# A change to a kernel

A Trainium2 kernel in raw Bass. Each change is traced through the code before it is run; then its result is given, and at the end why.

## The inputs

From the reference program:

~~~python
kernel_name = 'mk_decoder_preln_d2_seqx_r4_38a69a'
~~~

The reference program's inputs, by name, type and shape:

~~~text
x: float32 [8, 256, 256]
ctx_768: float32 [8, 256, 192]
L0_attn_Wq: float32 [4, 256, 256]
L0_attn_bq: float32 [4, 256]
L0_attn_Wk: float32 [4, 256, 256]
L0_attn_bk: float32 [4, 256]
L0_attn_Wv: float32 [4, 256, 256]
L0_attn_bv: float32 [4, 256]
L0_attn_Wo: float32 [4, 256, 256]
L0_attn_bo: float32 [4, 256]
L0_attn_W1: float32 [4, 256, 1024]
L0_attn_b1: float32 [4, 1024]
L0_attn_W2: float32 [4, 1024, 256]
L0_attn_b2: float32 [4, 256]
L0_attn_g1: float32 [4, 256]
L0_attn_be1: float32 [4, 256]
L0_attn_g2: float32 [4, 256]
L0_attn_be2: float32 [4, 256]
L0_attn_gf: float32 [256]
L0_attn_bef: float32 [256]
L0_xattn_Wv: float32 [128, 256]
L0_xattn_bv: float32 [128]
L0_xattn_Wt: float32 [128, 192]
L0_xattn_bt: float32 [128]
L0_ffn_gate_w: float32 [256, 8]
L0_ffn_w0: float32 [256, 256]
L0_ffn_b0: float32 [256]
L0_ffn_w1: float32 [256, 256]
L0_ffn_b1: float32 [256]
L1_attn_in_proj_w: float32 [1024, 256]
L1_attn_in_proj_b: float32 [1024]
L1_attn_conv_w: float32 [512, 1, 4]
L1_attn_conv_b: float32 [512]
L1_attn_x_proj_w: float32 [96, 512]
L1_attn_dt_proj_w: float32 [512, 64]
L1_attn_dt_proj_b: float32 [512]
L1_attn_out_proj_w: float32 [256, 512]
L1_attn_out_proj_b: float32 [256]
L1_attn_A_log: float32 [512, 16]
L1_attn_D: float32 [512]
L1_xattn_Wq: float32 [256, 512]
L1_xattn_Wk: float32 [192, 512]
L1_xattn_Wv: float32 [192, 512]
L1_xattn_Wo: float32 [512, 256]
L1_xattn_bo: float32 [256]
L1_ffn_Wr: float32 [256, 8]
L1_ffn_br: float32 [8]
L1_ffn_W1: float32 [8, 256, 1024]
L1_ffn_b1: float32 [8, 1024]
L1_ffn_W2: float32 [8, 1024, 256]
L1_ffn_b2: float32 [8, 256]
~~~

## The kernel

This version passes the check below. Parts that the changes do not touch are left out, as marked.

~~~python
import numpy as np
import concourse.bass as bass
from concourse import mybir
from contextlib import ExitStack
F32 = mybir.dt.float32
BF16 = mybir.dt.bfloat16
I32 = mybir.dt.int32
I16 = mybir.dt.int16
ALU = mybir.AluOpType
ACT = mybir.ActivationFunctionType
AX = mybir.AxisListType.X
P = 128
B, S, D = 8, 256, 256
N = B * S
NT = N // P
KC = D // P
PAIRS = B // 2
TT = 4
W = TT * P
L, H, HD, FF = 4, 16, 16, 1024
FM = FF // P
# ... lines 22 to 26 left out
IC = DI // P
NG = 2
UNITS = NS // NG * IC
QH, QD = 8, 64
QI = QH * QD
QC = QI // P
NE, EF, CAP = 8, 1024, N * 2 // 8
# ... lines 34 to 38 left out
SCALE = QD ** -0.5
# ... lines 40 to 46 stand in the diff
VALUE_COPIES = (0, 1, 6, 8)
LAST_SLOTS = (9, 12, 15, 18, 21, 24, 27, 30)
HEAD = "AAAAAAVVAAVVVVVAA"
HEAD_A, HEAD_V = HEAD.count("A"), HEAD.count("V")
LATE, LATE_X = 10, 2
# ... lines 52 to 56 left out
C_ALL = C_LOWER + NE * NE
# ... lines 58 to 73 left out
class Steps:
    def __init__(self, eng, sem):
        self.eng, self.sem, self.base, self.n = eng, sem, 0, 0
    def loop(self, it, per):
        self.enter()
        self.per = per
        self.at(it * per)
    def enter(self):
        self.start = self.base + self.n
    def at(self, done):
        self.base, self.n = self.start + done, 0
    def end_loop(self, times):
        assert self.n == self.per, (self.n, self.per)
        self.base, self.n = self.start + times * self.per, 0
    def mark(self, ins):
        self.n += 1
        ins.then_inc(self.sem, 1)
        return self.base + self.n
    def passed(self, count):
        self.eng.wait_ge(self.sem, count)
    def after(self, ins):
        self.passed(self.mark(ins))
    def apart(self, ins):
        self.n += 1
        ins.then_inc(self.sem, 1)
        hold(self.eng, self.sem, self.base + self.n)
def hold(eng, sem, value):
    eng.wait_ge(sem, value)
    eng.sem_inc(HELD[0], 1)
# ... lines 103 to 126 left out
        self.lone, self.score, self.tr, self.rows, self.out, self.av = lone, score, tr, out[0], out[1], av
class Arena:
    def __init__(self, tile, at):
        self.tile, self.at, self.top = tile, at, at
# ... lines 131 to 139 left out
def decoder(nc, t, out):
    ctx = ExitStack()
    def sem(name):
        return ctx.enter_context(nc.semaphore(name))
    ts = bass.ts
# ... lines 145 to 147 left out
    xst = keep(NT, D)
    hst = keep(NT, D)
    const = keep(C_ALL)
    stats, mv, ve, rstd = keep(TT, 6), keep(TT, 2), keep(TT), keep(TT)
# ... lines 152 to 158 left out
    wq, wk, wv, wo = a(KC, D), a(KC, D), a(KC, D), a(KC, D)
    qf, kf, kE, kO = a(KC, W), a(KC, W), a(KC, W), a(KC, W)
    hT = a(KC, W)
    vecs = a(7, D)
    w1, w2 = a(KC, FF), a(FM, D)
    qkb, qkb1 = a(2 * KC), a(2 * KC)
    b1 = a(FM)
# ... lines 166 to 170 left out
    reach, rden = expq[:, 0:KC, :], expq[:, KC:2 * KC, :]
# ... lines 172 to 188 left out
    r_gf, r_bef, r_out, r_xo = (rows2[:, i * D:(i + 1) * D] for i in range(4))
# ... lines 190 to 203 left out
        first = 0 if p is None else PAIRS - 2
# ... lines 205 to 209 left out
    zs, xs, dt, dtx = a(IC, W), a(IC, W), a(IC, W), a(IC, W)
    dtr_bc, more = a(W), a(W)
# ... lines 212 to 214 left out
    late = a.at
    Bs, Cs = zip(*((a(NG, W), a(NG, W)) for _ in range(2)))
    units_at = a.at
    dA, uh = [a(NG, W) for _ in range(2)], [a(NG, W) for _ in range(2)]
    dA.append(a(NG, W))
    uh.append(uh_2)
# ... lines 221 to 229 stand in the diff
    ctxN = a(W)
    a_top = a.at
    assert layers_top <= ctxN_at
    a = Arena(const, C_BD)
# ... lines 234 to 238 left out
    cnt, sel, top = a(NT, NE), a(NT, NE), [a(NT, NE) for _ in range(2)]
    picked, before, rank = a(NT, NE), a(NT, NE), a(NT, NE)
    lt, rk, base, over = ([a(NT) for _ in range(2)] for _ in range(4))
    tags = [a(NT, 2) for _ in range(2)]
# ... lines 243 to 248 stand in the diff
    b1e, b2e = [a(EF // P) for _ in range(2)], [a(D) for _ in range(2)]
    xg, xgT, gTe, ye = [a(TT, D) for _ in range(2)], a(KC, W), a(EF // P, W), [a(TT, D) for _ in range(2)]
    assert a.at <= ARENA, a.at
    rows_to = nc.dram_tensor("rows_to_experts", (NE * CAP, D), F32, kind="Internal").ap()
    bc_rows = nc.dram_tensor("bc_rows", (BC, W), F32, kind="Internal").ap()
    tags_to = nc.dram_tensor("tags_to_experts", (NE * CAP, 2), F32, kind="Internal").ap()
    pa = [ctx.enter_context(nc.psum_tensor(f"pa{i}", [P, 512], F32)) for i in range(4)]
    pt = [ctx.enter_context(nc.psum_tensor(f"pt{i}", [P, 512], F32)) for i in range(2)]
    po = [ctx.enter_context(nc.psum_tensor(f"po{i}", [P, 512], F32)) for i in range(2)]
# ... lines 258 to 260 left out
    def cross_banks(p, n):
        if p is None and n is None:
            return CrossBanks(True, lone_score, lone_tr, (lone_out, lone_out), (bank_av, pa[1]))
        return CrossBanks(False, (bank_score, bank_score), (bank_tr, bank_tr), (bank_tr, bank_score), (bank_av, bank_av))
# ... lines 265 to 274 stand in the diff
    ytr_done, ytr_out = sem("ytr_done"), sem("ytr_out")
# ... lines 276 to 279 left out
    reach_ready, den_done, den_out = sem("reach_ready"), sem("den_done"), sem("den_out")
    wo_done, r1_ready, y_ready, yb_ready = sem("wo_done"), sem("r1_ready"), sem("y_ready"), sem("yb_ready")
    up_done, gelu_ready, down_done, down_out = sem("up_done"), sem("gelu_ready"), sem("down_done"), sem("down_out")
    zero_ready, zeroed = sem("zero_ready"), sem("zeroed")
# ... lines 284 to 290 stand in the diff
    v2_done, v2_out = sem("v2_done"), sem("v2_out")
    proj_added = sem("proj_added")
    in_done, in_out, conv_ready, xs_ready, xp_done, xp_out = (
        sem(n) for n in ("in_done", "in_out", "conv_ready", "xs_ready", "xp_done", "xp_out"))
# ... lines 295 to 297 left out
        sem(n) for n in ("da_ready", "scan_done", "hc_ready", "ysum_done", "yg_ready", "proj_done"))
    s2_done, nm_ready, pexp_ready = (sem(n) for n in ("s2_done", "nm_ready", "pexp_ready"))
    pT_done, pT_out, av2_done, at2_ready, wo2_done = (sem(n) for n in ("pT_done", "pT_out", "av2_done", "at2_ready", "wo2_done"))
    route_done, wo2_out = sem("route_done"), sem("wo2_out")
# ... lines 302 to 313 stand in the diff
    LAST = L * PAIRS
# ... lines 315 to 317 left out
    W2_IN, CROSS_W_IN = 16 * 13, 16 * 6
    GROUPS = PAIRS + 4 * L * PAIRS + PAIRS
    def row(i, n):
        return vecs[:, i, :].unsqueeze(1).broadcast_to([P, n, D])
    def two(tile, s):
        return tile[:, 2 * s:2 * s + 2, :]
# ... lines 324 to 337 stand in the diff
            after(kf_ready, KC)
            sp.dma_start(qkb, t["qk_bias"][l]).then_inc(qkv_w_in, 16)
            after(vaug_ready, 2)
            after(xb_ready, 1)
            sp.dma_start(vecs[:, V_BV:V_G1, :], t["rows"][l, V_BV:V_G1].partition_broadcast(P)).then_inc(bvo_in, 16)
            after(wo_done, 2)
            sp.dma_start(wo, t["L0_attn_Wo"][l].rearrange("(k p) n -> p k n", p=P)).then_inc(wo_in, 16)
            after(y_ready, 2)
            sp.dma_start(vecs[:, V_G1:V_B2, :], t["rows"][l, V_G1:V_B2].partition_broadcast(P)).then_inc(ln1_in, 16)
            after(gelu_ready, FM)
            sp.dma_start(w1, t["L0_attn_W1"][l].rearrange("(k p) n -> p k n", p=P)).then_inc(w1_in, 16)
# ... lines 349 to 358 stand in the diff
        sp.dma_start(tags_to, t["tags"]).then_inc(tags_set, 16)
        for dst, name in ((w_sv, "sim_wv"), (w_gate, "gate"), (w_pair, "pair_w"), (w_in, "ssm_in"), (w_xp, "ssm_xp"),
                          (w_out, "ssm_out"), (w_r, "L1_ffn_Wr")):
            sp.dma_start(dst, t[name].rearrange("(k p) n -> p k n", p=P)).then_inc(w_in_2, 16)
        sp.dma_start(w_st[:, 0, :], t["sim_wt"][0:P, :]).then_inc(w_in_2, 16)
        sp.dma_start(w_st[DTR:P, 1, :], t["sim_wt"][P:CT, :]).then_inc(w_in_2, 16)
        for dst, name in ((w_dt, "ssm_dt"), (cols, "cols"), (acol, "a_log")):
# ... lines 366 to 372 stand in the diff
        context(0, ctxN, ctxN_more, ctxn_in)
        sp.wait_ge(h_ready, LAYERS_DONE)
        for dst, name in ((w_q, "L1_xattn_Wq"), (w_o, "L1_xattn_Wo")):
            sp.dma_start(dst, t[name].rearrange("(k p) n -> p k n", p=P)).then_inc(w_cross_in, 16)
        for dst, name in ((w_k, "L1_xattn_Wk"), (w_v, "L1_xattn_Wv")):
# ... lines 378 to 402 left out
        def expert_weights(e, j):
            sp.dma_start(w1e[j], t["L1_ffn_W1"][e].rearrange("(k p) n -> p k n", p=P)).then_inc(we_in[j], 16)
            sp.dma_start(b1e[j], t["b1e_cols"][e]).then_inc(we_in[j], 16)
            sp.dma_start(w2e[j], t["L1_ffn_W2"][e].rearrange("(m p) n -> p m n", p=P)).then_inc(we_in[j], 16)
            sp.dma_start(b2e[j], t["L1_ffn_b2"][e].partition_broadcast(P)).then_inc(we_in[j], 16)
        def expert_rows(e, j):
# ... lines 409 to 415 stand in the diff
            expert_weights(j, j)
        sp.dma_start(out[N:N + CAP, :].rearrange("(t p) d -> p t d", p=P), xst[:, 0:TT, :]).then_inc(out_done, 16)
# ... lines 418 to 432 left out
    def _(pool):
        step = Steps(pool, pool_step)
        def deviations(n, c, k):
            hold(pool, var_ready, n)
            step.apart(nc.gpsimd.tensor_scalar(ve[:, c:c + k], mv[:, c:c + k, 1], LN_EPS, None, ALU.add))
# ... lines 438 to 452 stand in the diff
                la, p = attn
            if after is not None:
                hold(pool, h_ready, 2 * n + 4)
                hold(pool, ht_done, 2 * n + 2)
                nc.gpsimd.tensor_copy(hbuf, hst[:, ts(after, TT), :]).then_inc(hbuf_ready, 1)
            if ffn:
                groups = 4 * m if end is None else 4 * m + end
# ... lines 460 to 463 left out
            if ffn:
# ... lines 465 to 467 left out
                for s in range(2):
                    hold(pool, y_ready, 2 * m + s + 1)
                    nc.gpsimd.tensor_tensor(two(yb, s), two(y, s), row(V_B2, 2), ALU.add).then_inc(yb_ready, 1)
            if attn:
                hold(pool, bvo_in, 16 * la + 16)
# ... lines 473 to 478 stand in the diff
                    deviations(PAIRS + groups + 3, 0, TT)
                    more = 1
# ... lines 481 to 503 left out
        def send_rows(first, end, places):
# ... lines 505 to 507 left out
            for i in range(first, end):
                if places == 1:
                    pool.wait_ge(av2_done, 16 * (PAIRS - 1) + i + 5)
                for k in range(2):
# ... lines 512 to 530 stand in the diff
                if p is None:
                    pool.sem_inc(xf_kept, 1)
                else:
                    nc.gpsimd.tensor_copy(hst[:, ts(q, TT), :], xr).then_inc(xf_kept, 1)
# ... lines 535 to 542 left out
        for i in range(NT):
            for k in range(2):
                nc.gpsimd.indirect_dma_start(
# ... lines 546 to 552 stand in the diff
            pool.wait_ge(slot_rows_ready, e + 1)
            for i in range(TT):
                pool.wait_ge(ye_ready[j], TT * (e // 2) + i + 1)
# ... lines 556 to 563 stand in the diff
            m = n - 1
            def input_evacuated(n, k):
                act.wait_ge(ht_done, 2 * n + k + 1)
                nc.scalar.copy(hT[:, k, :], po[k][:, :]).then_inc(ht_out, 1)
# ... lines 568 to 593 left out
            def scores_copied(s):
                block = 3 * s + 1
                if block >= SLOTS // 4:
                    act.wait_ge(av_done, BLOCKS * n + block - SLOTS // 4 + 1)
# ... lines 598 to 608 stand in the diff
        attention_and_ffn(act, layer)
        a_ = nc.scalar.activation
# ... lines 611 to 634 left out
        step = Steps(act, act_step)
# ... lines 636 to 641 left out
        def mixer(p, q, n, head_alone=False):
# ... lines 643 to 689 left out
            def x_half(c):
                act.wait_ge(in_done, 8 * n + c + 1)
                a_(xpad[:, c, :, 3:3 + S], x_banks[c][:, :].rearrange("p (s t) -> p s t", s=2), ACT.Identity,
                   bias=in_b[:, c:c + 1]).then_inc(in_out, 1)
            def z_half(c):
                act.wait_ge(in_done, 8 * n + IC + c + 1)
                a_(zs[:, c, :], z_banks[c][:, :], ACT.Silu, bias=in_b[:, IC + c:IC + c + 1]).then_inc(in_out, 1)
# ... lines 697 to 708 stand in the diff
                g, c = i // IC, i % IC
# ... lines 710 to 738 left out
            def cross(i):
                if i % 2 == 0 and 1 <= i // 2 <= 16:
                    u = i // 2 - 1
                    tile, h0 = u // 4, 4 * (u % 4 // 2) + u % 2
                    act.wait_ge(nm_ready, 16 * q + u + 1)
# ... lines 744 to 750 stand in the diff
                    value_out(VALUE_COPIES.index(i))
# ... lines 752 to 821 left out
            routed = LATE_X if q is not None and n is not None else 0
# ... lines 823 to 829 left out
            if p is not None:
                for k in range(4) if n is not None else ():
                    late(routed + k, kT[:, k, :], late_banks[k])
                for s in range(2):
                    late(routed + 4 + s, xnT[:, :, s * S:(s + 1) * S], late_banks[s])
            if n is not None:
                step.at(ACT_STEPS * n)
# ... lines 837 to 889 stand in the diff
                last = v.bn_stats(out=stats[:, i, :], in_=hst[:, pair * TT + i, :])
            step.apart(last)
# ... lines 892 to 894 left out
        def end_added(pair, group):
            dve.wait_ge(rstd_ready, group)
            rows, old = hst[:, ts(pair, TT), :], xst[:, ts(pair, TT), :]
# ... lines 898 to 903 left out
        def layer(n, attn, ffn, end, after, head=None):
# ... lines 905 to 941 left out
            if attn:
# ... lines 943 to 965 left out
                for s in range(2):
                    dve.wait_ge(v_done, 2 * n + s + 1)
                    for i in range(2):
                        last = v.tensor_tensor(vpad[:, 2 * s + i, :].rearrange("p (h e) -> p h e", h=H)[:, :, 0:HD],
# ... lines 970 to 978 stand in the diff
                    dve.wait_ge(av_done, BLOCKS * n + block - SLOTS // 4 + 1)
                for g in range(4):
                    dve.wait_ge(sc_done, 4 * (BLOCKS * n + block) + g + 1)
                    v.tensor_tensor(scm[:, (4 * block + g) % SLOTS, :, :], pa[g][:, :].rearrange("p (h q) -> p h q", h=4),
                                    tri.unsqueeze(1).broadcast_to([P, 4, P]), ALU.mult).then_inc(scm_ready, 1)
            def divide(s):
                dve.wait_ge(av_done, BLOCKS * n + 3 * s + 3)
                v.tensor_tensor(attT[:, :, s * S:(s + 1) * S], pt[s][:, :].rearrange("p (k t) -> p k t", k=KC),
                                rden[:, :, s * S:(s + 1) * S], ALU.mult).then_inc(att_ready, 1)
# ... lines 988 to 996 left out
            if head is not None:
# ... lines 998 to 1011 left out
                assert step.n == FFN_STEPS + END_STEPS + HEAD_ALONE, step.n
# ... lines 1013 to 1018 stand in the diff
                end_added(end, PAIRS + 4 * m + ended + 3)
            if ffn:
# ... lines 1021 to 1113 left out
        def mixer(p, q, n, head_alone=False):
# ... lines 1115 to 1126 left out
            def wide(r, n):
                return r.unsqueeze(1).broadcast_to([P, n, r.shape[1]])
            def rows_of(pair):
                return [xst[:, bass.ds(pair * TT + i, 1), :].rearrange("p a d -> p (a d)") for i in range(TT)]
# ... lines 1131 to 1145 left out
            def inverse(count, norm):
                dve.wait_ge(head_a, HEAD_A * n + count)
                step.after(v.tensor_scalar(norm, norm, NORM_MIN, None, ALU.max))
                step.after(v.reciprocal(norm, norm))
# ... lines 1150 to 1179 left out
            def head(i):
# ... lines 1181 to 1216 left out
                if i == 22:
                    scaled(head_groups[2], rows_of(n), xnt).then_inc(xn_ready, 1)
            if head_alone:
                return head
            def cross(i):
# ... lines 1222 to 1229 stand in the diff
                    step.after(v.reciprocal(sm[:, tile, :], sm[:, tile, :]))
                    v.tensor_tensor(at2.rearrange("p (h d) -> p h d", h=QH), at.av[tile % 2][:, :].rearrange("p (h d) -> p h d", h=QH),
                                    sm[:, tile, :].unsqueeze(2).broadcast_to([P, QH, QD]), ALU.mult).then_inc(at2_ready, 1)
                if i % 8 == 3 + drain and i >= 11 + drain:
# ... lines 1234 to 1241 stand in the diff
                if c == 0:
# ... lines 1243 to 1261 left out
            def convolved(c):
                dve.wait_ge(in_out, 8 * n + c + 1)
                dst = xs[:, c, :].rearrange("p (s t) -> p s t", s=2)
                for tap in range(KCONV):
                    at = KCONV - 1 - tap
                    src, w_tap = xpad[:, c, :, at:at + S], cw[:, c, at:at + 1]
# ... lines 1268 to 1274 left out
            def step_sizes():
                halves = [slice(0, IC // 2), slice(IC // 2, IC)]
# ... lines 1277 to 1288 stand in the diff
                    v.tensor_tensor(dt[:, half], dt[:, half], soft_l[:, half], ALU.add).then_inc(dt_ready, 1)
                    dve.wait_ge(dt_ready, 2 * n + k + 1)
                    v.tensor_tensor(dtx[:, half], dt[:, half], xs[:, half], ALU.mult).then_inc(dtx_ready, 1)
# ... lines 1292 to 1310 left out
            if n is not None:
# ... lines 1312 to 1314 left out
                if first:
# ... lines 1316 to 1334 stand in the diff
                scaled(tail_group + 1, rows, xnt).then_inc(xn_ready, 1)
            if q is not None:
                statistics(rows_of(q))
# ... lines 1338 to 1360 left out
        chosen(NT - TT, NT)
# ... lines 1362 to 1369 stand in the diff
                def evicted(s):
                    dve.wait_ge(down3_done[j], 2 * q + s + 1)
                    v.tensor_tensor(two(ye[j], s), po[s][:, :].rearrange("p (t d) -> p t d", t=2),
                                    b2e[j].unsqueeze(1).broadcast_to([P, 2, D]), ALU.add).then_inc(down3_out[j], 1)
                def rows_of_slots():
                    dve.wait_ge(tags_in[j], 16 * q + 16)
                    v.tensor_scalar(slot_rows[j], slot_tags[j][:, :, 0], 0.0, None, ALU.add).then_inc(slot_rows_ready, 1)
                def gated(s):
                    dve.wait_ge(down3_out[j], 2 * q + s + 1)
                    for i in (2 * s, 2 * s + 1):
                        v.tensor_scalar(ye[j][:, i, :], ye[j][:, i, :], slot_tags[j][:, i, 1:2], None, ALU.mult).then_inc(ye_ready[j], 1)
                if first and j == 0:
                    evicted(0)
                    evicted(1)
                    rows_of_slots()
                    gated(0)
                    gated(1)
                else:
                    rows_of_slots()
                    for s in range(2):
# ... lines 1390 to 1397 stand in the diff
        def transposed(dst, src):
            return nc.tensor.transpose(dst, src, ident)
        pe.wait_ge(const_in, 16)
        def layer(n, attn, ffn, end, after):
            m = n - 1
            def scores(block):
                s, part = block // 3, block % 3
                keys_of, rows_of = 2 * s + part // 2, 2 * s + (part + 1) // 2
# ... lines 1406 to 1610 left out
        def kept_busy(bank, count):
            for _ in range(count):
                mm(bank[:, :], ident, last_kT[:, 0, :], start=True, stop=True)
        def mixer(p, q, n, head_alone=False):
# ... lines 1615 to 1710 left out
            def scores2(u, banks=at.score, keys=last_kT if at.lone else kT):
                tile, j, e = u // 4, u % 4 // 2, u % 2
                if u > ahead:
# ... lines 1714 to 1719 stand in the diff
                last.then_inc(s2_done, 1)
# ... lines 1721 to 1933 left out
            if p is not None:
                for m in range(4):
                    if n is None and m == 3:
                        pe.wait_ge(late_out, late_base + LATE - 2)
                        scores2(0, lone_score, last_kT)
# ... lines 1939 to 1944 stand in the diff
# ... lines 1945 to 1947 left out
            if p is not None:
                pe.wait_ge(late_out, late_base + LATE + (LATE_X if q is not None else 0))
# ... lines 1950 to 1985 stand in the diff
    c = np.ascontiguousarray
    rows = [f["L0_attn_" + n] for n in ("bv", "bo", "g1", "be1", "b2", "g2", "be2")]
# ... lines 1988 to 2030 left out
~~~

## The check

Each version is built for the chip and then run in the instruction-level simulator with its race detector on. The run must end, and the outputs must be finite and agree with the reference within bounds. A version can fail by a data race, a semaphore race, a deadlock, NaN or inf, wrong values, a read of memory that it has not written, or a refusal by the build. The simulator fills memory that was never written with NaN and refuses most reads of bytes that still belong to an earlier tile.

## Change 1, to the kernel above

~~~diff
--- before.py
+++ after.py
@@ -40,7 +40,7 @@
 ATTN_STEPS, FFN_STEPS = 4, 12
 BLOCKS, SLOTS = 6, 12
 END_STEPS, HEAD_ALONE = 5, 28
-HEAD_STEPS, TAIL_STEPS, CROSS_STEPS = 47, 5, 22
+HEAD_STEPS, TAIL_STEPS, CROSS_STEPS = 45, 5, 5
 ACT_STEPS = 2 * UNITS
 CROSS_SLOTS = 38
 ROUTED_EARLY = 36
@@ -221,9 +221,9 @@
     def chunks_at(at):
         return arena[:, at:at + IC * W].rearrange("p (c t) -> p c t", c=IC)
     xpad = arena[:, units_at:units_at + IC * 2 * (S + KCONV - 1)].rearrange("p (c s t) -> p c s t", c=IC, s=2)
-    soft_e, soft_l, soft_d, soft_r = chunks_at(units_at), chunks_at(units_at + IC * W), dtx, chunks_at(late + 2 * NG * W)
+    soft_e, soft_l, soft_d = chunks_at(units_at), chunks_at(units_at + IC * W), dtx
     qT, kT, vv = a(QC, W), a(QC, W), a(TT, QI)
-    mx, nm, sm = a(4, 2), a(4, 2), a(TT, QH)
+    nm, sm = a(4, 2), a(TT, QH)
     pexp, pT = [a(2, S) for _ in range(2)], [a(4, P) for _ in range(2)]
     at2, at2T = a(QI), a(QC, P)
     ctxN_at = a.at
@@ -243,6 +243,7 @@
     gate = [one[:, :, 1] for one in tags]
     gexp = a(NT)
     into = [a(NT).bitcast(I32) for _ in range(2)]
+    last_base = a(TT, D)
     slot_tags, slot_rows = [a(TT, 2) for _ in range(2)], [a(TT).bitcast(I32) for _ in range(2)]
     weights_at = a.at
     w1e, w2e = [a(KC, EF) for _ in range(2)], [a(EF // P, D) for _ in range(2)]
@@ -265,10 +266,12 @@
     value_banks, route_banks, route_bank = (po[1], po[1], po[0], po[0]), (pa[2], pa[3]), pa[2]
     lone_score, lone_tr, lone_out = (pt[1], pt[0]), (po[0], pa[3]), pa[2]
     dt_banks, late_banks = (pa[3], pa[0], pa[1], pa[2]), (po[0], po[1], pt[0], pt[1])
+    last_banks = (po[0], po[1], pa[0], pa[1])
     const_in, x_in = sem("const_in"), [sem(f"x_in{p}") for p in range(PAIRS)]
     qkv_w_in, wo_in, w1_in, w2_in = sem("qkv_w_in"), sem("wo_in"), sem("w1_in"), sem("w2_in")
     bvo_in, ln1_in, ln2_in = sem("bvo_in"), sem("ln1_in"), sem("ln2_in")
     dve_step, pool_step, act_step = sem("dve_step"), sem("pool_step"), sem("act_step")
+    first_step = sem("first_step")
     var_ready, rstd_ready = sem("var_ready"), sem("rstd_ready")
     h_ready, hbuf_ready, xb_ready = sem("h_ready"), sem("hbuf_ready"), sem("xb_ready")
     ht_done, ht_out = sem("ht_done"), sem("ht_out")
@@ -284,7 +287,7 @@
     out_done = sem("out_done")
     w_cross_in = sem("w_cross_in")
     w_in_2, ctx_in, a_exp, a_ready = sem("w_in_2"), sem("ctx_in"), sem("a_exp"), sem("a_ready")
-    xn_ready, xc_ready, xf_kept = sem("xn_ready"), sem("xc_ready"), sem("xf_kept")
+    xn_ready, xf_kept = sem("xn_ready"), sem("xf_kept")
     ctxn_in, head_done, head_a, head_v = sem("ctxn_in"), sem("head_done"), sem("head_a"), sem("head_v")
     ge_ready, sil_ready = sem("ge_ready"), sem("sil_ready")
     late_done, late_out, tail_tr = sem("late_done"), sem("late_out"), sem("tail_tr")
@@ -302,12 +305,14 @@
     u_ready, dtx_ready = sem("u_ready"), sem("dtx_ready")
     at2T_done, at2T_out = sem("at2T_done"), sem("at2T_out")
     xr_ready = sem("xr_ready")
+    r_out_added, r_xo_added = sem("r_out_added"), sem("r_xo_added")
     soft_e_ready, soft_u_ready, abs_ready, relu_ready = sem("soft_e_ready"), sem("soft_u_ready"), sem("abs_ready"), sem("relu_ready")
     logits_ready, sel_ready, rank_done, lt_ready, gexp_ready, places_ready = (
         sem(n) for n in ("logits_ready", "sel_ready", "rank_done", "lt_ready", "gexp_ready", "places_ready"))
     scattered, tr3_done, tr3_out, up3_done, gelu3_ready = (sem(n) for n in ("scattered", "tr3_done", "tr3_out", "up3_done", "gelu3_ready"))
     we_in, xg_in, down3_done, ye_ready, ye_added = ([sem(f"{n}{j}") for j in range(2)] for n in ("we_in", "xg_in", "down3_done", "ye_ready", "ye_added"))
     down3_out, tags_in = ([sem(f"{n}{j}") for j in range(2)] for n in ("down3_out", "tags_in"))
+    last_base_in, last_base_ready, last_down_done = sem("last_base_in"), sem("last_base_ready"), sem("last_down_done")
     tokens_in, tags_set, tags_ready, tags_sent, slot_rows_ready = sem("tokens_in"), sem("tags_set"), sem("tags_ready"), sem("tags_sent"), sem("slot_rows_ready")
     HELD[0] = sem("held")
     V_BV, V_BO, V_G1, V_BE1, V_B2, V_G2, V_BE2 = range(7)
@@ -324,14 +329,31 @@
     block = ctx.enter_context(nc.Block())
     @block.sync
     def _(sp):
-        sp.dma_start(const, t["consts"]).then_inc(const_in, 16)
-        for p in range(PAIRS):
+        def rows_in_pair(p):
             sp.dma_start(xst[:, TT * p:TT * p + TT, :],
                          t["x"][p * W:(p + 1) * W, :].rearrange("(t p) d -> p t d", p=P)).then_inc(x_in[p], 16)
-        def layer_weights(l, first):
+        def square(tile, name, l, done):
+            sp.dma_start(tile, t[name][l].rearrange("(k p) n -> p k n", p=P)).then_inc(done, 16)
+        def first_weights():
+            rows_in_pair(0)
+            sp.dma_start(const, t["consts"]).then_inc(const_in, 16)
+            square(wq, "L0_attn_Wq", 0, qkv_w_in)
+            sp.dma_start(qkb, t["qk_bias"][0]).then_inc(qkv_w_in, 16)
+            square(wk, "L0_attn_Wk", 0, qkv_w_in)
+            square(wv, "L0_attn_Wv", 0, qkv_w_in)
+            rows_in_pair(1)
+            sp.dma_start(vecs[:, V_BV:V_G1, :], t["rows"][0, V_BV:V_G1].partition_broadcast(P)).then_inc(bvo_in, 16)
+            rows_in_pair(2)
+            rows_in_pair(3)
+            square(wo, "L0_attn_Wo", 0, wo_in)
+            square(w1, "L0_attn_W1", 0, w1_in)
+            sp.dma_start(b1, t["b1_cols"][0]).then_inc(w1_in, 16)
+            sp.dma_start(vecs[:, V_G1:V_B2, :], t["rows"][0, V_G1:V_B2].partition_broadcast(P)).then_inc(ln1_in, 16)
+            sp.dma_start(w2, t["L0_attn_W2"][0].rearrange("(m p) n -> p m n", p=P)).then_inc(w2_in, 16)
+            sp.dma_start(vecs[:, V_B2:, :], t["rows"][0, V_B2:].partition_broadcast(P)).then_inc(ln2_in, 16)
+        def layer_weights(l):
             def after(sem, per_pair):
-                if not first:
-                    sp.wait_ge(sem, l * PAIRS * per_pair)
+                sp.wait_ge(sem, l * PAIRS * per_pair)
             after(v_done, 2)
             for tile, name in ((wq, "L0_attn_Wq"), (wk, "L0_attn_Wk"), (wv, "L0_attn_Wv")):
                 sp.dma_start(tile, t[name][l].rearrange("(k p) n -> p k n", p=P)).then_inc(qkv_w_in, 16)
@@ -349,10 +371,9 @@
             sp.dma_start(b1, t["b1_cols"][l]).then_inc(w1_in, 16)
             after(down_done, 2)
             sp.dma_start(w2, t["L0_attn_W2"][l].rearrange("(m p) n -> p m n", p=P)).then_inc(w2_in, 16)
-            if not first:
-                sp.wait_ge(h_ready, 2 * PAIRS + 2 * l * PAIRS)
+            sp.wait_ge(h_ready, 2 * PAIRS + 2 * l * PAIRS)
             sp.dma_start(vecs[:, V_B2:, :], t["rows"][l, V_B2:].partition_broadcast(P)).then_inc(ln2_in, 16)
-        layer_weights(0, True)
+        first_weights()
         sp.wait_ge(zero_ready, 1)
         for q in range(4):
             sp.dma_start(rows_to.rearrange("(q p r) d -> q p (r d)", q=4, p=P)[q], zero).then_inc(zeroed, 16)
@@ -366,7 +387,7 @@
             sp.dma_start(dst, t[name]).then_inc(w_in_2, 16)
         sp.dma_start(rows2, t["rows2"].partition_broadcast(P)).then_inc(w_in_2, 16)
         with sp.Fori(1, L) as l:
-            layer_weights(l, False)
+            layer_weights(l)
         def context(p, first, more, done):
             sp.dma_start(first, t["ctxT"][0:P, ts(p, W)]).then_inc(done, 16)
             sp.dma_start(more, t["ctxT"][P:CT, ts(p, W)]).then_inc(done, 16)
@@ -409,7 +430,7 @@
             sp.dma_start(xg[j], rows_to[ts(e, CAP), :].rearrange("(t p) d -> p t d", p=P)).then_inc(xg_in[j], 16)
         def slot_tags_in(e, j):
             sp.dma_start(slot_tags[j], tags_to[ts(e, CAP), :].rearrange("(t p) c -> p t c", p=P)).then_inc(tags_in[j], 16)
-        sp.wait_ge(xc_ready, PAIRS)
+        sp.wait_ge(proj_added, 2 * PAIRS)
         for one in tags:
             sp.dma_start(one, t["tokens"]).then_inc(tokens_in, 16)
         for j in range(2):
@@ -438,15 +459,10 @@
             nc.gpsimd.tensor_tensor(rstd[:, c:c + k], ve[:, c:c + k], mhalf[:, 0:k], ALU.pow).then_inc(rstd_ready, 1)
         nc.gpsimd.memset(zero, 0.0).then_inc(zero_ready, 1)
         hold(pool, const_in, 16)
-        step.enter()
         deviations(1, 0, TT)
         pool.wait_ge(h_ready, 2)
         nc.gpsimd.tensor_copy(hbuf, hst[:, 0:TT, :]).then_inc(hbuf_ready, 1)
-        with pool.Fori(1, PAIRS) as p:
-            step.at(p)
-            deviations(p + 1, 0, TT)
-        step.at(PAIRS)
-        step.enter()
+        deviations(2, 0, TT)
         def layer(n, attn, ffn, end, after):
             m = n - 1
             if attn:
@@ -473,6 +489,10 @@
                 if ffn:
                     hold(pool, r1_ready, 2 * m + 2)
                 nc.gpsimd.tensor_tensor(xb, hst[:, ts(p, TT), :], row(V_BO, TT), ALU.add).then_inc(xb_ready, 1)
+            if not ffn:
+                for p in range(2, PAIRS):
+                    deviations(p + 1, 0, TT)
+                step.enter()
             if ffn:
                 more = 0
                 if end is not None:
@@ -512,19 +532,31 @@
                     nc.gpsimd.indirect_dma_start(
                         out=rows_to, out_offset=bass.IndirectOffsetOnAxis(ap=into[k][:, i:i + 1], axis=0), in_=hst[:, i, :], in_offset=None,
                         bounds_check=NE * CAP - 1, oob_is_err=False).then_inc(scattered, 16)
+        def bias_added(pair, row, done):
+            nc.gpsimd.dma_start(out=xst[:, ts(pair, TT), :], in_=row.unsqueeze(1).broadcast_to([P, TT, D]), accum_op=ALU.add).then_inc(done, 16)
         def mixer(p, q, n):
             heads, tails, ends = begun(p, q)
             groups = 3 * heads + tails + ends
             step.at(groups + 1)
+            if n is not None and p is None:
+                hold(pool, xn_ready, 3)
+                hold(pool, w_in_2, W2_IN)
+                bias_added(n, r_out, r_out_added)
             if p is None and n is None:
                 send_rows(0, NT - TT, 1)
             if n is not None and p is not None:
                 for k in range(3):
                     deviations(GROUPS + groups + k + 1, 0, TT)
+                hold(pool, xn_ready, groups + 3)
+                hold(pool, r_out_added, 16 * p + 16)
+                bias_added(n, r_out, r_out_added)
             more = 3 if n is not None else 0
             if p is not None:
                 deviations(GROUPS + groups + more + 1, 0, TT)
                 more += 1
+                if n is not None:
+                    hold(pool, xn_ready, 3 * heads + tails + 4)
+                    bias_added(p, r_xo, r_xo_added)
             if q is not None:
                 deviations(GROUPS + groups + more + 1, 0, TT)
                 hold(pool, xr_ready, q + 1)
@@ -546,7 +578,7 @@
                     out=tags_to, out_offset=bass.IndirectOffsetOnAxis(ap=into[k][:, i:i + 1], axis=0), in_=tags[k][:, i, :], in_offset=None,
                     bounds_check=NE * CAP - 1, oob_is_err=False).then_inc(tags_sent, 16)
         pool.wait_ge(out_done, 16 * (PAIRS + 1))
-        for e in range(NE):
+        for e in range(NE - 1):
             j = e % 2
             if e:
                 pool.wait_ge(ye_added[1 - j], 16 * TT * ((e + 1) // 2))
@@ -556,8 +588,20 @@
                 nc.gpsimd.indirect_dma_start(
                     out=out, out_offset=bass.IndirectOffsetOnAxis(ap=slot_rows[j][:, i:i + 1], axis=0), in_=ye[j][:, i, :], in_offset=None,
                     bounds_check=N + CAP - 1, oob_is_err=True, compute_op=ALU.add).then_inc(ye_added[j], 16)
-        for j in range(2):
-            pool.wait_ge(ye_added[j], 16 * TT * (NE // 2))
+        pool.wait_ge(ye_added[0], 16 * TT * (NE // 2))
+        pool.wait_ge(slot_rows_ready, NE)
+        for i in range(TT):
+            nc.gpsimd.indirect_dma_start(
+                out=last_base[:, i, :], out_offset=None, in_=out,
+                in_offset=bass.IndirectOffsetOnAxis(ap=slot_rows[1][:, i:i + 1], axis=0),
+                bounds_check=N + CAP - 1, oob_is_err=False).then_inc(last_base_in, 16)
+        pool.wait_ge(last_base_in, 16 * TT)
+        for i in range(TT):
+            pool.wait_ge(ye_ready[1], TT * (NE // 2 - 1) + i + 1)
+            nc.gpsimd.indirect_dma_start(
+                out=out, out_offset=bass.IndirectOffsetOnAxis(ap=slot_rows[1][:, i:i + 1], axis=0), in_=ye[1][:, i, :], in_offset=None,
+                bounds_check=N + CAP - 1, oob_is_err=False).then_inc(ye_added[1], 16)
+        pool.wait_ge(ye_added[1], 16 * TT * (NE // 2))
     @block.scalar
     def _(act):
         def layer(n, attn, ffn, end, after):
@@ -598,11 +642,11 @@
                 for g in range(4):
                     act.wait_ge(sc_done, 4 * (BLOCKS * n + block) + g + 1)
                     nc.scalar.copy(scm[:, (4 * block + g) % SLOTS, :, :], pa[g][:, :].rearrange("p (h q) -> p h q", h=4)).then_inc(sco_ready, 1)
-            if not ffn:
-                act.wait_ge(zeroed, 16 * 4)
             if attn:
                 scores_copied(0)
                 scores_copied(1)
+                if not ffn:
+                    act.wait_ge(zeroed, 16 * 4)
                 if after is not None:
                     for k in range(KC):
                         input_evacuated(n + 1, k)
@@ -697,12 +741,15 @@
             def conv_silu(c):
                 act.wait_ge(conv_ready, IC * n + c + 1)
                 a_(xs[:, c, :], xs[:, c, :], ACT.Silu).then_inc(xs_ready, 1)
-            def late(k, dst, bank):
+            def late(k, dst, bank, scale=None):
                 act.wait_ge(late_done, LATE * tails + LATE_X * ends + k + 1)
                 bank = bank[:, :]
                 if len(dst.shape) == 3:
                     bank = bank.rearrange("p (k t) -> p k t", k=KC)
-                nc.scalar.copy(dst, bank).then_inc(late_out, 1)
+                if scale is None:
+                    nc.scalar.copy(dst, bank).then_inc(late_out, 1)
+                else:
+                    a_(dst, bank, ACT.Copy, scale=scale).then_inc(late_out, 1)
             def past_start(tile):
                 return tile.rearrange("p n (s t) -> p (n s) t", s=2)[:, :, 1:]
             def decay_exp(i, p):
@@ -744,7 +791,7 @@
                     if u >= 2:
                         act.wait_ge(pT_done, 16 * q + u - 1)
                     for b in range(2):
-                        last = a_(pexp[u % 2][:, b, :], at.score[u % 2][:, b * S:(b + 1) * S], ACT.Exp, bias=nm[:, u % 4, b:b + 1], scale=SCALE,
+                        last = a_(pexp[u % 2][:, b, :], at.score[u % 2][:, b * S:(b + 1) * S], ACT.Exp, bias=nm[:, u % 4, b:b + 1], scale=-1.0,
                                   accum_out=sm[:, tile, h0 + 2 * b:h0 + 2 * b + 1])
                     last.then_inc(pexp_ready, 1)
                 if i in VALUE_COPIES and not at.lone:
@@ -837,53 +884,56 @@
                 decay_value(0, decay_steps(0, decay_exp(0, n), n))
             if p is not None:
                 for k in range(4):
-                    late(routed + 6 + k, qT[:, k, :], late_banks[(6 + k) % 4])
+                    late(routed + 6 + k, qT[:, k, :], late_banks[(6 + k) % 4], -SCALE)
             if n is None:
                 for s in range(2):
                     late((LATE if p is not None else 0) + s, xrT[:, :, s * S:(s + 1) * S], route_banks[s])
         last_layer_and_first_head(mixer(None, None, 0, True))
         ssm_and_cross(act, mixer)
         top_gates(NT - TT, NT, 2)
-        with act.Fori(0, NE // 2) as q:
-            for j in range(2):
-                for s in range(2):
-                    act.wait_ge(tr3_done, 4 * q + 2 * j + s + 1)
-                    nc.scalar.copy(xgT[:, :, s * S:(s + 1) * S], pt[s][:, :].rearrange("p (k t) -> p k t", k=KC)).then_inc(tr3_out, 1)
-                act.wait_ge(we_in[j], 64 * q + 64)
-                for m in range(EF // P):
-                    act.wait_ge(up3_done, 16 * q + 8 * j + m + 1)
-                    a_(gTe[:, m, :], pa[m % 4][:, :], ACT.Gelu, bias=b1e[j][:, m:m + 1]).then_inc(gelu3_ready, 1)
+        def expert_rows_out(q, j):
+            for s in range(2):
+                act.wait_ge(tr3_done, 4 * q + 2 * j + s + 1)
+                nc.scalar.copy(xgT[:, :, s * S:(s + 1) * S], pt[s][:, :].rearrange("p (k t) -> p k t", k=KC)).then_inc(tr3_out, 1)
+        def expert_gelus(q, j):
+            act.wait_ge(we_in[j], 64 * q + 64)
+            for m in range(EF // P):
+                act.wait_ge(up3_done, 16 * q + 8 * j + m + 1)
+                a_(gTe[:, m, :], pa[m % 4][:, :], ACT.Gelu, bias=b1e[j][:, m:m + 1]).then_inc(gelu3_ready, 1)
+        expert_rows_out(0, 0)
+        with act.Fori(0, NE // 2 - 1) as q:
+            expert_gelus(q, 0)
+            expert_rows_out(q, 1)
+            expert_gelus(q, 1)
+            expert_rows_out(q + 1, 0)
+        expert_gelus(NE // 2 - 1, 0)
+        expert_rows_out(NE // 2 - 1, 1)
+        expert_gelus(NE // 2 - 1, 1)
     @block.vector
     def _(dve):
         step = Steps(dve, dve_step)
         v = nc.vector
-        def normalise(n, c, src, dst):
-            for i, one in enumerate(src):
-                last = v.bn_stats(out=stats[:, c + i, :], in_=one)
-            step.apart(last)
-            for i in range(len(src)):
-                last = v.bn_aggr(out=mv[:, c + i, :], in_=stats[:, c + i, :])
+        first = Steps(dve, first_step)
+        def first_statistics(p):
+            dve.wait_ge(x_in[p], 16)
+            for i in range(TT):
+                last = v.bn_stats(out=stats[:, i, :], in_=xst[:, p * TT + i, :])
+            first.apart(last)
+            for i in range(TT):
+                last = v.bn_aggr(out=mv[:, i, :], in_=stats[:, i, :])
             last.then_inc(var_ready, 1)
-            dve.wait_ge(rstd_ready, n)
-            for i, one in enumerate(src):
-                last = v.tensor_scalar(dst[i], one, mv[:, c + i, 0:1], rstd[:, c + i:c + i + 1], ALU.subtract, ALU.mult)
-            return last
+        def first_normalised(p):
+            dve.wait_ge(rstd_ready, p + 1)
+            for i in range(TT):
+                last = v.tensor_scalar(hst[:, p * TT + i, :], xst[:, p * TT + i, :], mv[:, i, 0:1], rstd[:, i:i + 1], ALU.subtract, ALU.mult)
+            last.then_inc(h_ready, 2)
+        first_statistics(0)
         step.after(v.memset(vpad, 0.0))
+        step.enter()
         dve.wait_ge(const_in, 16)
-        step.enter()
-        def first_rows(p):
-            step.at(p)
-            at = [bass.ds(p * TT + i, 1) for i in range(TT)]
-            normalise(p + 1, 0, [xst[:, j, :].rearrange("p a d -> p (a d)") for j in at],
-                      [hst[:, j, :].rearrange("p a d -> p (a d)") for j in at]).then_inc(h_ready, 2)
-        dve.wait_ge(x_in[0], 16)
-        first_rows(0)
-        for p in range(1, PAIRS):
-            dve.wait_ge(x_in[p], 16)
-        with dve.Fori(1, PAIRS) as p:
-            first_rows(p)
-        step.at(PAIRS)
-        step.enter()
+        first_normalised(0)
+        first_statistics(1)
+        first_normalised(1)
         def end_statistics(pair):
             dve.wait_ge(w_in_2, W2_IN)
             for i in range(TT):
@@ -970,9 +1020,12 @@
                                                po[s][:, ts(i, D)].rearrange("p (h e) -> p h e", h=H),
                                                vecs[:, V_BV, :].rearrange("p (h e) -> p h e", h=H), ALU.add)
                     last.then_inc(vaug_ready, 1)
+            def inverse(c):
+                dve.wait_ge(den_out, 2 * n + c + 1)
+                step.after(v.reciprocal(rden[:, c, :], rden[:, c, :]))
+            if attn and ffn:
                 for c in range(KC):
-                    dve.wait_ge(den_out, 2 * n + c + 1)
-                    step.after(v.reciprocal(rden[:, c, :], rden[:, c, :]))
+                    inverse(c)
             def mask_scores(tile):
                 block = 3 * (tile // 2) + 2 * (tile % 2)
                 if block >= SLOTS // 4:
@@ -1013,6 +1066,21 @@
                 return
             if end is not None:
                 end_statistics(end)
+            if attn and not ffn:
+                mask_scores(0)
+                inverse(0)
+                first_statistics(2)
+                mask_scores(1)
+                first_normalised(2)
+                inverse(1)
+                mask_scores(2)
+                first_statistics(3)
+                divide(0)
+                first_normalised(3)
+                mask_scores(3)
+                divide(1)
+                assert step.n == ATTN_STEPS
+                return
             if attn:
                 mask_scores(0)
             if end is not None:
@@ -1222,8 +1290,7 @@
                 if i % 2 == 0 and i // 2 < 16:
                     u = i // 2
                     dve.wait_ge(s2_done, 16 * q + u + 1)
-                    step.after(v.tensor_reduce(mx[:, u % 4, :], at.score[u % 2][:, :].rearrange("p (b j) -> p b j", b=2), AX, ALU.max))
-                    v.tensor_scalar(nm[:, u % 4, :], mx[:, u % 4, :], -SCALE, None, ALU.mult).then_inc(nm_ready, 1)
+                    v.tensor_reduce(nm[:, u % 4, :], at.score[u % 2][:, :].rearrange("p (b j) -> p b j", b=2), AX, ALU.min).then_inc(nm_ready, 1)
                 if i % 8 == 0 and i >= 8:
                     tile = i // 8 - 1
                     dve.wait_ge(av2_done, 16 * q + 4 * tile + 4)
@@ -1234,8 +1301,8 @@
                     tile = (i - 11 - drain) // 8
                     row_of = xst[:, bass.ds(q * TT + tile, 1), :].rearrange("p a d -> p (a d)")
                     dve.wait_ge(wo2_done, 4 * q + tile + 1)
-                    if tile == 0:
-                        dve.wait_ge(xc_ready, q + 1)
+                    if tile == 0 and not at.lone:
+                        dve.wait_ge(r_xo_added, 16 * q + 16)
                     v.tensor_tensor(row_of, at.out[:, 0:D], row_of, ALU.add).then_inc(wo2_out, 1)
             def drive(i):
                 g, c = i // IC, i % IC
@@ -1277,12 +1344,10 @@
                 for k, half in enumerate(halves):
                     dve.wait_ge(soft_e_ready, 2 * n + k + 1)
                     v.tensor_scalar(soft_d[:, half], soft_e[:, half], 1.0, None, ALU.add).then_inc(soft_u_ready, 1)
-                step.after(v.tensor_scalar(soft_r, soft_e, 0.5, -1.0, ALU.mult, ALU.add))
                 dve.wait_ge(soft_u_ready, 2 * n + 2)
                 step.after(v.scalar_tensor_tensor(soft_e, soft_d, 1.0, soft_e, ALU.subtract, ALU.subtract))
-                step.after(v.tensor_tensor(soft_e, soft_e, soft_r, ALU.mult))
                 dve.wait_ge(relu_ready, IC * n + IC)
-                step.after(v.tensor_tensor(dt, dt, soft_e, ALU.add))
+                step.after(v.tensor_tensor(dt, dt, soft_e, ALU.subtract))
                 for k, half in enumerate(halves):
                     dve.wait_ge(soft_ready, 2 * n + k + 1)
                     step.after(v.scalar_tensor_tensor(soft_l[:, half], soft_d[:, half], 1.0, soft_l[:, half], ALU.is_gt, ALU.mult))
@@ -1316,19 +1381,18 @@
                     end_statistics(PAIRS - 1)
                     end_added(PAIRS - 1, GROUPS + 3)
             if p is not None:
-                rows, pair = rows_of(p), xst[:, ts(p, TT), :]
+                rows = rows_of(p)
                 for s in range(2):
                     half = xst[:, bass.ds(p * TT + 2 * s, 2), :]
                     dve.wait_ge(proj_done, 2 * p + s + 1)
+                    if s == 0:
+                        dve.wait_ge(r_out_added, 16 * p + 16)
                     v.tensor_tensor(half, (proj_banks if n is not None else last_proj_banks)[s][:, :].rearrange("p (t d) -> p t d", t=2), half, ALU.add).then_inc(proj_added, 1)
-                dve.wait_ge(proj_added, 2 * p + 2)
-                v.tensor_tensor(pair, pair, wide(r_out, TT), ALU.add).then_inc(xc_ready, 1)
-                hold(dve, xc_ready, p + 1)
+                hold(dve, proj_added, 2 * p + 2)
                 statistics(rows)
             if q is not None:
                 cross(UNITS + 3 + drain)
                 dve.wait_ge(wo2_out, 4 * q + 4)
-                step.apart(v.tensor_tensor(xst[:, ts(q, TT), :], xst[:, ts(q, TT), :], wide(r_xo, TT), ALU.add))
             if p is not None:
                 if q is not None:
                     dve.wait_ge(tail_tr, p)
@@ -1362,8 +1426,23 @@
         ranked(NT - TT, NT, 2)
         placed(NT - TT, NT)
         weighed(NT - TT, NT, 2)
-        def experts_out(q, first):
-            for j in range(2):
+        def last_expert_out():
+            q = NE // 2 - 1
+            dve.wait_ge(we_in[1], 64 * q + 64)
+            dve.wait_ge(ye_added[1], 16 * TT * q)
+            dve.wait_ge(tags_in[1], 16 * q + 16)
+            v.tensor_scalar(slot_rows[1], slot_tags[1][:, :, 0], 0.0, None, ALU.add).then_inc(slot_rows_ready, 1)
+            dve.wait_ge(last_base_in, 16 * TT)
+            for i in range(TT):
+                v.scalar_tensor_tensor(last_base[:, i, :], b2e[1], slot_tags[1][:, i, 1:2], last_base[:, i, :], ALU.mult, ALU.add)\
+                    .then_inc(last_base_ready, 1)
+            for i in range(TT):
+                dve.wait_ge(last_base_ready, i + 1)
+                dve.wait_ge(last_down_done, i + 1)
+                v.scalar_tensor_tensor(ye[1][:, i, :], last_banks[i][:, 0:D], slot_tags[1][:, i, 1:2], last_base[:, i, :], ALU.mult, ALU.add)\
+                    .then_inc(ye_ready[1], 1)
+        def experts_out(q, first, count=2):
+            for j in range(count):
                 dve.wait_ge(we_in[j], 64 * q + 64)
                 if not first:
                     dve.wait_ge(ye_added[j], 16 * TT * q)
@@ -1390,8 +1469,10 @@
                         evicted(s)
                         gated(s)
         experts_out(0, True)
-        with dve.Fori(1, NE // 2) as q:
+        with dve.Fori(1, NE // 2 - 1) as q:
             experts_out(q, False)
+        experts_out(NE // 2 - 1, False, 1)
+        last_expert_out()
     @block.tensor
     def _(pe):
         mm = nc.tensor.matmul
@@ -1714,6 +1795,8 @@
                     pe.wait_ge(pexp_ready, 16 * q + u - ahead)
                 if not at.lone and u >= 6 and u % 4 == 2:
                     pe.wait_ge(wo2_out, 4 * q + u // 4)
+                if at.lone:
+                    kept_busy(banks[u % 2], 1)
                 for b in range(2):
                     last = mm(banks[u % 2][:, b * S:(b + 1) * S], qT[ts(e, QD), 2 * j + b, ts(tile, P)],
                               keys[ts(e, QD), 2 * j + b, (tile // 2) * S:(tile // 2 + 1) * S], start=True, stop=True)
@@ -1939,6 +2022,8 @@
                     queries(m)
             if n is None:
                 rows_routed()
+                if p is not None:
+                    kept_busy(pa[1], 1)
                 router(late_base + (LATE if p is not None else 0) + LATE_X)
             if p is not None:
                 if q is not None and n is not None:
@@ -1950,36 +2035,56 @@
         last_layer_and_first_head(mixer(None, None, 0, True))
         ssm_and_cross(pe, mixer)
         ranks(NT - TT, NT, 2)
-        def experts(q, first):
-            for j in range(2):
-                pe.wait_ge(xg_in[j], 16 * q + 16)
-                for s in range(2):
-                    if j:
-                        pe.wait_ge(tr3_out, 4 * q + s + 1)
-                    for c in range(KC):
-                        for i in range(2):
-                            last = transposed(pt[s][:, ts(2 * c + i, P)], xg[j][:, 2 * s + i, ts(c, P)])
-                    last.then_inc(tr3_done, 1)
-                pe.wait_ge(we_in[j], 64 * q + 64)
-                pe.wait_ge(tr3_out, 4 * q + 2 * j + 2)
+        def expert_transposed(q, j):
+            pe.wait_ge(xg_in[j], 16 * q + 16)
+            for s in range(2):
+                for c in range(KC):
+                    for i in range(2):
+                        last = transposed(pt[s][:, ts(2 * c + i, P)], xg[j][:, 2 * s + i, ts(c, P)])
+                last.then_inc(tr3_done, 1)
+        def expert_up(q, j):
+            pe.wait_ge(we_in[j], 64 * q + 64)
+            pe.wait_ge(tr3_out, 4 * q + 2 * j + 2)
+            for m in range(EF // P):
+                if m >= 4:
+                    pe.wait_ge(gelu3_ready, 16 * q + 8 * j + m - 3)
+                for c in range(KC):
+                    last = mm(pa[m % 4][:, :], w1e[j][:, c, ts(m, P)], xgT[:, c, :], start=c == 0, stop=c == KC - 1)
+                last.then_inc(up3_done, 1)
+        def expert_down(q, j, first=False):
+            if not first:
+                pe.wait_ge(down3_out[1 - j], 2 * q + 2 * j)
+            for s in range(2):
+                for i in range(2):
+                    for m in range(EF // P):
+                        if s == 0 and i == 0:
+                            pe.wait_ge(gelu3_ready, 16 * q + 8 * j + m + 1)
+                        last = mm(po[s][:, ts(i, D)], gTe[:, m, ts(2 * s + i, P)], w2e[j][:, m, :], start=m == 0, stop=m == EF // P - 1)
+                last.then_inc(down3_done[j], 1)
+        def last_down():
+            q = NE // 2 - 1
+            pe.wait_ge(down3_out[0], NE)
+            for i in range(TT):
                 for m in range(EF // P):
-                    if m >= 4:
-                        pe.wait_ge(gelu3_ready, 16 * q + 8 * j + m - 3)
-                    for c in range(KC):
-                        last = mm(pa[m % 4][:, :], w1e[j][:, c, ts(m, P)], xgT[:, c, :], start=c == 0, stop=c == KC - 1)
-                    last.then_inc(up3_done, 1)
-                if j or not first:
-                    pe.wait_ge(down3_out[1 - j], 2 * q + 2 * j)
-                for s in range(2):
-                    for i in range(2):
-                        for m in range(EF // P):
-                            if s == 0 and i == 0:
-                                pe.wait_ge(gelu3_ready, 16 * q + 8 * j + m + 1)
-                            last = mm(po[s][:, ts(i, D)], gTe[:, m, ts(2 * s + i, P)], w2e[j][:, m, :], start=m == 0, stop=m == EF // P - 1)
-                    last.then_inc(down3_done[j], 1)
-        experts(0, True)
-        with pe.Fori(1, NE // 2) as q:
-            experts(q, False)
+                    if i == 0:
+                        pe.wait_ge(gelu3_ready, 16 * q + 8 + m + 1)
+                    last = mm(last_banks[i][:, 0:D], gTe[:, m, ts(i, P)], w2e[1][:, m, :], start=m == 0, stop=m == EF // P - 1)
+                last.then_inc(last_down_done, 1)
+        def experts(q, first=False, more=True):
+            expert_up(q, 0)
+            expert_transposed(q, 1)
+            expert_down(q, 0, first)
+            expert_up(q, 1)
+            if more:
+                expert_transposed(q + 1, 0)
+                expert_down(q, 1)
+            else:
+                last_down()
+        expert_transposed(0, 0)
+        experts(0, first=True)
+        with pe.Fori(1, NE // 2 - 1) as q:
+            experts(q)
+        experts(NE // 2 - 1, more=False)
     ctx.close()
 def host_arrays(inputs):
     f = {k: np.asarray(a) for k, a in inputs.items()}
~~~

### Trace

1. Hunks, in order.
- Constants: HEAD_STEPS 47→45, CROSS_STEPS 22→5. `soft_r` and `mx` are dropped.
- New names: `last_base` tile, `last_banks` (po0, po1, pa0, pa1), `first_step`, `r_out_added`, `r_xo_added` and the `last_*` semaphores. `xc_ready` is removed.
- SP: `first_weights` reorders the first loads; the wait before the tags loads becomes `proj_added` 2*PAIRS.
- Pool: early deviations move into the layer, `bias_added` accumulating DMAs appear, and the last expert uses gather plus plain scatter.
- ACT: the `zeroed` wait moves, qT is scaled by -SCALE, exp uses scale -1.0, expert loops are rotated.
- DVE: pairs 2 and 3 are normalised inside the first attention; reduce is ALU.min; the r_out and r_xo adds are removed; `last_expert_out` is added.
- PE: `kept_busy` calls, rotated experts, `last_down`.

2. Step counts. Softplus loses two `step.after` (the `soft_r` op and the multiply by it): 47-2=45. Cross loses 16 `step.after` reductions and one `step.apart`: 22-17=5. Four reciprocals remain, and one further step that would be in left-out lines. The counts agree.

3. Does the sign flip hold? qT holds -SCALE·q, so scores are -s. ALU.min gives -max(s). ACT computes `exp(-1.0*score + nm)` = exp(s - max s). Every tile's qT goes through `late(..., -SCALE)`, including the one the lone tick uses. The arithmetic is unchanged. For softplus, the old correction was err·(0.5e-1) and the new one is -err; err is a rounding residue of 1+e, so the difference is negligible.

4. First statistics. DVE runs `first_statistics(0)`, and pool's `deviations(1)` feeds `first_normalised(0)`. `first_statistics(1)` rewrites `mv` on the same engine after the in-order normalise issue. Could it overwrite `mv` still being read? bn_aggr follows `first.apart(last)`, whose semaphore wait is on a bn_stats issued after those reads on a strict FIFO. Pairs 2 and 3 come in the `attn and not ffn` block, where pool runs `deviations(3)` and `deviations(4)` after `xb`. `xb` needs h_ready of its pair, vectors in and `wo`-side reuse. Nothing printed there closes a cycle.

5. Experts. PE order is up(q,0), transposed(q,1), down(q,0), up(q,1), transposed(q+1,0), down(q,1); ACT is gelus(q,0), rows_out(q,1), gelus(q,1), rows_out(q+1,0). Is `pt[s]` overwritten before its copy? `expert_transposed(q,1)` follows up(q,0), which waited `tr3_out` 4q+2, so the earlier copies are finished. Does ACT overwrite xgT while up(q,0) reads it? `expert_rows_out(q,1)` needs tr3_done from a transpose issued after the last up matmul; TensorE matmuls complete in program order. That one is ordered.

6. Last expert. The gather needs slot_rows_ready = 8: e=0..6 give 7, and `last_expert_out` increments before it waits for `last_base_in`. Pool issues the gather after ye_added[0] = 256, so all even scatters have landed. Odd ones: at e=6 pool waits ye_added[1] ≥ 16*4*3. `last_down` writes pa0 and pa1; the m=7 gelu wait covers all reads of the pa banks, and down3_out[0] = 8 covers po. The output is scattered only after `last_base_in` 64. Closed by those waits.

7. Bias DMAs, tick layout. Printed conditions give, for PAIRS=4: n=0; n=1,p=0; n=2,p=1,q=0; n=3,p=2,q=1; p=3,q=2; q=3 alone. `groups = 3 * heads + tails + ends` counts rstd groups already made: three per head, one per tail, one per end. The body of `begun` is left out, but the uses `GROUPS + groups + k + 1` and `LATE * tails + LATE_X * ends` require those to be counts of finished parts. At n=3: heads 3, tails 2, ends 1, groups 12.

8. Question: what does `hold(pool, xn_ready, groups + 3)` wait for? `xn_ready` is raised by head groups (`scaled(head_groups[2], ...).then_inc(xn_ready, 1)`) and by the tail (`scaled(tail_group + 1, rows, xnt).then_inc(xn_ready, 1)`). The end's result has its own semaphore, `xr_ready` (`hold(pool, xr_ready, q + 1)`). So after the head of this tick, xn_ready is 3·heads+3+tails; the tail makes it 3·heads+tails+4, which is exactly the value in the later hold for r_xo.

9. Numbers. n=1: heads 1, tails 0, ends 0, wait 6; available 6. n=2: 6+1+0+3 = 10; available 9+1 = 10. n=3: 9+2+1+3 = 15; the head of n=3 brings only 12+2 = 14. The fifteenth comes from the tail of p=2.

10. Can the tail proceed? It needs rstd from pool's `deviations(GROUPS + groups + more + 1, 0, TT)`, which pool issues after the hold. Pool waits for 15, while DVE's tail `scaled` waits for a rstd that pool has not reached. DVE's tail also needs `r_out_added` 16p+16 = 48 for pair 2; that was issued in tick n=2 and is satisfied, so it does not help. A cycle of pool and DVE results. If an unseen end did raise xn_ready, then the `3 * heads + tails + 4` hold would be one short at n=3 instead and the accumulate could overlap the tail's reads of xst; the separate `xr_ready` speaks against that.

11. r_xo for pair 3. `bias_added(p, r_xo, ...)` runs only with `n is not None`, so p=0,1,2. For p=3, n is None, the DVE add is gone, and `if tile == 0 and not at.lone` skips the wait. No printed line adds r_xo to pair 3, so its values would lack the bias if the run ended.

12. Weighing: the missing r_xo would show as wrong values only at comparison. The wait of 15 at n=3 is met sooner and does not depend on schedule, so the run is expected to stop with pool and DVE waiting on each other. The remaining doubt lies in the left-out body of `begun` and unseen increments of xn_ready.

Verdict before the run: it deadlocks (chance of passing: 6 in 100).

### Result

The version deadlocked.

~~~text
DeadlockException: Deadlock detected!
simulate(): machine quiescent with 14 timeline(s) still parked — deadlock:
  Core 0: DVE waits for PL, PL waits for DVE.
  The program has branches, so an instruction said to be still to come may never run.
  Core 0: DVE is stuck at I-7170 (TensorScalarPtr, kernel.py:1209): rstd_ready (Sem117) is 87 and must be >= 88. PL I-941 (TensorTensor, kernel.py:459) adds 1 on each pass of its loop, and PL is stuck in that loop at I-961; 7 more instructions would add to it.
  Core 0: P
~~~

## Trying a fix

Steps 8 to 10 found this cycle. DVE's `rstd_ready` 87 is 72+12+3 in tick n=3; 88 is the tail group Pool's `groups + 3` hold delays. `ends` must leave that count. Step 11's missing `r_xo` for pair 3 is mended too, with its DVE wait.

~~~diff
--- before.py
+++ after.py
@@ -548,5 +548,5 @@
                 for k in range(3):
                     deviations(GROUPS + groups + k + 1, 0, TT)
-                hold(pool, xn_ready, groups + 3)
+                hold(pool, xn_ready, 3 * heads + tails + 3)
                 hold(pool, r_out_added, 16 * p + 16)
                 bias_added(n, r_out, r_out_added)
@@ -555,7 +555,6 @@
                 deviations(GROUPS + groups + more + 1, 0, TT)
                 more += 1
-                if n is not None:
-                    hold(pool, xn_ready, 3 * heads + tails + 4)
-                    bias_added(p, r_xo, r_xo_added)
+                hold(pool, xn_ready, 3 * heads + tails + more)
+                bias_added(p, r_xo, r_xo_added)
             if q is not None:
                 deviations(GROUPS + groups + more + 1, 0, TT)
@@ -1302,5 +1301,5 @@
                     row_of = xst[:, bass.ds(q * TT + tile, 1), :].rearrange("p a d -> p (a d)")
                     dve.wait_ge(wo2_done, 4 * q + tile + 1)
-                    if tile == 0 and not at.lone:
+                    if tile == 0:
                         dve.wait_ge(r_xo_added, 16 * q + 16)
                     v.tensor_tensor(row_of, at.out[:, 0:D], row_of, ALU.add).then_inc(wo2_out, 1)
~~~

At n=3 Pool now waits for 14, which the head supplies, so group 88 follows. For p=3 the hold is 12+3+1=16, met by that tick's tail, and DVE's lone wait of 64 is met by the fourth `r_xo` DMA. The risks are the unseen counts of `begun` for p=3 and a fault in the rewritten expert section, which has not yet run. Chance of passing: 80 in 100.

The patched version passed the check.

The run confirms that a hold on 14 ends the deadlock and that the expert section completes; it was not run on a chip. The first edit cures the fault and gives up no overlap that the change could have had. The pair 3 edits, a fourth `r_xo` DMA and its DVE wait, were not tested alone, so the run does not show that the check needs them. Their hold rests on the left-out body of `begun`.

## Why change 1 failed

The rule comes from the code: a wait can count only what some line increments before the waiting engine has to move on. An end appears to signal through `xr_ready`, so it adds nothing to `xn_ready`. Before the change the DVE added `r_out` itself, in its own order, and the printed Pool lines went from the head groups to the tail group with no hold on `xn_ready` between. A chip would hang as well, since the value cannot be reached on any schedule; the Trainium skill's page "Debugging Trainium Hangs" lists unsatisfiable waits among the causes. No chip run was made.

The trace in hindsight. Steps 8 to 10 decided it, and the arithmetic of steps 7 and 9 holds.

Step 12 says "the missing r_xo would show as wrong values", which no run printed here tested. Step 11 read the printed lines: none of them adds `r_xo` to pair 3. The patched version adds it and passes, but that does not show whether the check would have caught the omission.

Step 10's doubt, that an end might raise `xn_ready`, is settled: with such an increment the hold at n=3 would be met. Step 7 inferred the left-out body of `begun`, and the message bears it out for n=3. Step 4 rested partly on left-out lines, as did step 2's remaining cross step.

To carry over. When a wait's threshold reuses a progress total kept for another semaphore, list the increments of the semaphore waited on and compare the two at the first tick where each term is nonzero. Here the `ends` term first counted at n=3.
